# A change to a kernel

A Trainium2 kernel in raw Bass. Each change is traced through the code before it is run; then its result is given, and at the end why.

## The reference

~~~python
import numpy as np
import jax
import jax.numpy as jnp
def _softmax(x, axis=-1):
    return jax.nn.softmax(x, axis=axis)
def _gelu(x):
    return jax.nn.gelu(x, approximate=True)
def _silu(x):
    return jax.nn.silu(x)
def _sigmoid(x):
    return jax.nn.sigmoid(x)
def _layernorm(x, axis=-1, eps=1e-05):
    m = jnp.mean(x, axis=axis, keepdims=True)
    v = jnp.var(x, axis=axis, keepdims=True)
    return (x - m) / jnp.sqrt(v + eps)
def _scatter_add(tgt, idx, src, axis=0):
    return tgt.at[idx].add(src)
def _segment_sum(src, seg, n):
    return jax.ops.segment_sum(src, seg, n)
kernel_name = 'mk_adj_resnorm_d1_adj_r2_6f2131'
def setup_inputs(seed: int=0):
    np.random.seed(seed)
    _w = jnp.asarray
    def _rec_inputs():
        import jax
        import jax.numpy as jnp
        _gk = jax.random.key(seed)
        x = 0.5 + 0.2887 * jax.random.normal(jax.random.fold_in(_gk, 1), (4096, 256), jnp.float32)
        _a = jax.random.bernoulli(jax.random.fold_in(_gk, 2), 0.00195312, (4096, 4096))
        _a = jnp.logical_or(_a, jnp.eye(4096, dtype=bool))
        _af = _a.astype(jnp.float32)
        _af = _af * jax.random.uniform(jax.random.fold_in(_gk, 3), (4096, 4096), jnp.float32, 0.05, 1)
        adj = _af
        return (x, adj)
    x, adj = _rec_inputs()
    def _L0_gnn_setup():
        import jax, jax.numpy as jnp
        import numpy as np
        N = 4096
        IN_C = 256
        OUT_C = 256
        key = jax.random.key(seed)
        k1, k2, k3 = jax.random.split(key, 3)
        adj_matrix = jax.random.uniform(k1, (N, N), dtype=jnp.float32)
        x = jax.random.uniform(k2, (N, IN_C), dtype=jnp.float32)
        weight = jax.random.uniform(k3, (IN_C, OUT_C), dtype=jnp.float32) / 4 - 0.125
        return {'x': x, 'adj_matrix': adj_matrix, 'weight': weight}
    _L0_gnn_all = _L0_gnn_setup()
    _L0_gnn_in = {k: v for k, v in _L0_gnn_all.items() if k in ('weight',)}
    del _L0_gnn_all
    return {'x': x, 'adj': adj, 'L0_gnn_weight': _L0_gnn_in['weight']}
def reference(x, adj, L0_gnn_weight):
    import jax
    import jax.numpy as jnp
    def _L0_gnn_ref(x, adj_matrix, weight):
        import jax, jax.numpy as jnp
        import numpy as np
        N = 4096
        IN_C = 256
        OUT_C = 256
        n = adj_matrix.shape[0]
        deg = jnp.sum(adj_matrix, axis=1)
        dinv = (deg + 1.0) ** (-0.5)
        aug = dinv[:, None] * (adj_matrix + jnp.eye(n, dtype=adj_matrix.dtype)) * dinv[None, :]
        return jax.nn.relu(aug @ x @ weight)
    x = _layernorm(x + _L0_gnn_ref(x, adj, L0_gnn_weight), axis=-1)
    return x
_drawn_inputs = setup_inputs
def setup_inputs(seed=0):
    import zlib
    import numpy as np
    out = dict(_drawn_inputs(seed))
    spreads = {}
    factors = {}
    for name, (base, spread) in spreads.items():
        noise = np.random.default_rng([zlib.crc32(name.encode()), seed]).standard_normal(out[name].shape)
        drawn = base * np.exp(spread * noise) if base else spread * noise
        out[name] = jnp.asarray(drawn.astype(out[name].dtype))
    for name, factor in factors.items():
        out[name] = (out[name] * factor).astype(out[name].dtype)
    return out
~~~

## The kernel

This version passes the check below.

~~~python
import concourse.bass as bass
from concourse import mybir
from contextlib import ExitStack
P = 128
N = 4096
C = 256
CT = C // P
R = 512
T = R // P
B = N // R
BLK = T * R
HALF = BLK // 2
EPS = 1e-5
RAW_SLOTS = 4
SPLIT_SLOTS = 2
NAT_SLOTS = 2
XT_SLOTS = 2
X_SLOTS = 4
EARLY = 3
def tri(k):
    return k * (k + 1) // 2
PHASE1 = tri(B)
TOTAL = B * B
def upper(k):
    return sum(B - 1 - r for r in range(k))
def schedule():
    rows = [(k, tri(k), 0, k + 1) for k in range(B)]
    rows += [(k, PHASE1 + upper(k), k + 1, B - 1 - k) for k in range(B - 1)]
    return rows
def nat_turns(k):
    left, slots = B - 1 - k, k - 1
    turns = [left // slots + (i < left % slots) for i in range(slots)]
    return turns + [0] * (k + 1 - slots)
def build(nc, at, nat, xt, w, x, out):
    f32 = mybir.dt.float32
    f32r = mybir.dt.float32r
    ALU = mybir.AluOpType
    ACT = mybir.ActivationFunctionType
    AX = mybir.AxisListType
    ctx = ExitStack()
    with ctx:
        def sb(name, shape, dt=f32):
            return ctx.enter_context(nc.sbuf_tensor(name, shape, dt))
        def bank(name):
            return ctx.enter_context(nc.psum_tensor(name, [P, 512], f32))
        def sem(name):
            return ctx.enter_context(nc.semaphore(name))
        raw = sb("raw", [P, RAW_SLOTS * BLK + R])
        hi = sb("hi", [P, SPLIT_SLOTS * BLK], f32r)
        lo = sb("lo", [P, SPLIT_SLOTS * BLK], f32r)
        hi_f = hi[:, :].bitcast(f32)
        natx = sb("natx", [P, NAT_SLOTS * BLK])
        y = sb("y", [P, N // P, 2, C], f32r)
        y_f = y[:, :, :, :].bitcast(f32)
        xw = sb("xw", [P, N // P, C])
        colsum = sb("colsum", [P, BLK])
        folded = sb("folded", [P, R])
        xts = sb("xts", [P, XT_SLOTS, CT, R])
        ws = sb("ws", [P, CT, C])
        ones = sb("ones", [P, 1])
        ident = sb("ident", [P, P])
        natsum = sb("natsum", [P, B, T, B])
        natdeg = sb("natdeg", [P, T])
        deg = sb("deg", [P, T])
        root = sb("root", [P, T])
        inv = sb("inv", [P, T])
        tmp = sb("tmp", [P, T])
        dinv = sb("dinv", [P, N // P])
        stats = sb("stats", [P, T, 6])
        moments = sb("moments", [P, T, 2])
        var = sb("var", [P, T])
        rstd = sb("rstd", [P, T])
        zbanks = [[bank(f"z{s}{c}") for c in range(CT)] for s in range(2)]
        side = [bank(f"side{h}") for h in range(2)]
        deg_bank = bank("degsum")
        w_loaded = sem("w_loaded")
        xt_loaded = [sem(f"xt_loaded{s}") for s in range(XT_SLOTS)]
        raw_loaded = [sem(f"raw_loaded{s}") for s in range(RAW_SLOTS)]
        nat_loaded = [sem(f"nat_loaded{s}") for s in range(NAT_SLOTS)]
        x_loaded = [sem(f"x_loaded{s}") for s in range(X_SLOTS)]
        stored = [sem(f"stored{s}") for s in range(X_SLOTS)]
        raw_ready = sem("raw_ready")
        ident_zero = sem("ident_zero")
        ident_ready = sem("ident_ready")
        consts = sem("consts")
        xw_done = sem("xw_done")
        xw_copied = sem("xw_copied")
        diag_ready = sem("diag_ready")
        hi_ready = sem("hi_ready")
        lo_ready = sem("lo_ready")
        halves_used = sem("halves_used")
        summed = sem("summed")
        fold_done = sem("fold_done")
        nat_summed = sem("nat_summed")
        deg_summed = sem("deg_summed")
        var_ready = sem("var_ready")
        root_ready = sem("root_ready")
        dinv_ready = sem("dinv_ready")
        yhi_ready = sem("yhi_ready")
        y_ready = sem("y_ready")
        z_copied = sem("z_copied")
        z_added = sem("z_added")
        turned = sem("turned")
        relu_done = sem("relu_done")
        normed = sem("normed")
        step = sem("step")
        DIAG = [tri(k) + k for k in range(B)]
        ROWS = schedule()
        FINISH = [B - 1] + list(range(B - 1))
        LAST = [ROWS[B - 1 + e][1] + ROWS[B - 1 + e][3] - 1 for e in range(B)]
        SUMMED = [tri(k - 1) + max(j, 1) if k else 0 for k in range(B) for j in range(k + 1)]
        def raw_at(n, a=0, size=BLK):
            return raw[:, bass.ds((n % RAW_SLOTS) * BLK + a, size)]
        def split_at(tensor, n, a=0, size=BLK):
            return tensor[:, bass.ds((n % SPLIT_SLOTS) * BLK + a, size)]
        def zt(k):
            return xw[:, k * T:(k + 1) * T, :].rearrange("p t c -> p (t c)").rearrange(
                "p (c r) -> p c r", c=CT)
        def xslot(e):
            s = e % X_SLOTS
            return natx[:, s * T * C:(s + 1) * T * C].rearrange("p (t c) -> p t c", c=C)
        def relu_slot(e):
            return xts[:, e % XT_SLOTS, :, :].rearrange("p c r -> p (c r)").rearrange(
                "p (t c) -> p t c", c=C)
        def sweep(eng, start, stop, body):
            if stop - start >= 3:
                with eng.Fori(start, stop) as n:
                    body(n)
            else:
                for n in range(start, stop):
                    body(n)
        block = ctx.enter_context(nc.Block())
        @block.sync
        def _(sp):
            sp.dma_start(ws[:, :, :], w).then_inc(w_loaded, 16)
            def load_xt(b):
                if b >= XT_SLOTS:
                    sp.wait_ge(xw_done, 2 * (b - XT_SLOTS) + 2)
                sp.dma_start(xts[:, b % XT_SLOTS, :, :], xt[b]).then_inc(xt_loaded[b % XT_SLOTS], 16)
            def load_raw(n):
                if n >= RAW_SLOTS:
                    sp.wait_ge(lo_ready, 2 * (n - RAW_SLOTS) + 2)
                    if 1 <= n - RAW_SLOTS < tri(EARLY):
                        sp.wait_ge(summed, SUMMED[n - RAW_SLOTS])
                sp.dma_start(raw_at(n), at[n]).then_inc(raw_loaded[n % RAW_SLOTS], 16)
            def load_nat(m):
                if m >= NAT_SLOTS:
                    sp.wait_ge(nat_summed, m - NAT_SLOTS + 1)
                s = m % NAT_SLOTS
                sp.dma_start(natx[:, s * BLK:(s + 1) * BLK], nat[m]).then_inc(nat_loaded[s], 16)
            load_xt(0)
            load_xt(1)
            for k in range(B):
                if k < EARLY:
                    for j in range(k + 1):
                        load_raw(tri(k) + j)
                    for i in range(B - 1 - k):
                        load_nat(upper(k) + i)
                        if k == 0 and i + XT_SLOTS < B:
                            load_xt(i + XT_SLOTS)
                else:
                    m = upper(k)
                    for j, turns in enumerate(nat_turns(k)):
                        load_raw(tri(k) + j)
                        for _ in range(turns):
                            load_nat(m)
                            m += 1
            sp.wait_ge(nat_summed, upper(B))
            def load_x(e):
                if e >= X_SLOTS:
                    sp.wait_ge(stored[e % X_SLOTS], 16 * (e // X_SLOTS))
                sp.dma_start(xslot(e), x[FINISH[e]]).then_inc(x_loaded[e % X_SLOTS], 16)
            def store(e):
                sp.wait_ge(normed, T * (e + 1))
                sp.dma_start(out[FINISH[e]], xslot(e)).then_inc(stored[e % X_SLOTS], 16)
            for e in range(X_SLOTS):
                load_x(e)
            n = PHASE1
            for e in range(B):
                stop = min(TOTAL, LAST[e] + RAW_SLOTS + 5)
                for i in range(n, stop):
                    load_raw(i)
                n = max(n, stop)
                store(e)
                if e + X_SLOTS < B:
                    load_x(e + X_SLOTS)
            for s in range(X_SLOTS):
                sp.wait_ge(stored[s], 16 * len(range(s, B, X_SLOTS)))
        @block.gpsimd
        def _(pool):
            nc.gpsimd.memset(ident[:, :], 0.0).then_inc(ident_zero, 1)
            pool.wait_ge(ident_zero, 1)
            nc.gpsimd.affine_select(out=ident[:, :], in_=ident[:, :], compare_op=ALU.not_equal, fill=1.0,
                                    base=0, pattern=[[-1, P]], channel_multiplier=1).then_inc(ident_ready, 1)
            with pool.Fori(0, TOTAL // RAW_SLOTS) as i:
                for s in range(RAW_SLOTS):
                    pool.wait_ge(raw_loaded[s], 16 * (i + 1))
                    pool.sem_inc(raw_ready, 1)
        @block.scalar
        def _(act):
            def round_hi(n):
                act.wait_ge(raw_ready, n + 1)
                for h in range(2):
                    if not isinstance(n, int) or n >= SPLIT_SLOTS:
                        act.wait_ge(halves_used, 2 * (n - SPLIT_SLOTS) + h + 1)
                    nc.scalar.activation(split_at(hi, n, h * HALF, HALF), raw_at(n, h * HALF, HALF),
                                         ACT.Copy).then_inc(hi_ready, 1)
            def round_diag(k):
                act.wait_ge(diag_ready, k + 1)
                round_hi(DIAG[k])
            def sum_nat(k, i):
                m = upper(k) + i
                s = m % NAT_SLOTS
                act.wait_ge(nat_loaded[s], 16 * (m // NAT_SLOTS + 1))
                if m == 0:
                    act.wait_ge(consts, 1)
                for t in range(T):
                    a = natx[:, s * BLK + t * R:s * BLK + (t + 1) * R]
                    last = nc.scalar.activation(a, a, ACT.Copy, accum_out=natsum[:, k, t, i:i + 1])
                last.then_inc(nat_summed, 1)
            def copy_xw(b):
                for h in range(2):
                    act.wait_ge(xw_done, 2 * b + h + 1)
                    nc.scalar.activation(xw[:, b * T + 2 * h:b * T + 2 * h + 2, :], side[h][:, :],
                                         ACT.Copy).then_inc(xw_copied, 1)
            def take_root(i, src):
                act.wait_ge(var_ready, i + 1)
                nc.scalar.activation(root[:, :], src[:, :], ACT.Sqrt).then_inc(root_ready, 1)
            def hi_of_y(k):
                act.wait_ge(dinv_ready, k + 1)
                for t in range(k * T, (k + 1) * T):
                    nc.scalar.activation(y[:, t, 0, :], xw[:, t, :], ACT.Copy,
                                         scale=dinv[:, t:t + 1]).then_inc(yhi_ready, 1)
            def copy_z(k):
                act.wait_ge(halves_used, 2 * DIAG[k] + 2)
                act.wait_ge(y_ready, k + 1)
                for c in range(CT):
                    last = nc.scalar.activation(zt(k)[:, c, :], zbanks[k % 2][c][:, :], ACT.Copy)
                last.then_inc(z_copied, 1)
            def relu(e):
                k = FINISH[e]
                if e >= XT_SLOTS:
                    act.wait_ge(var_ready, B + e - XT_SLOTS + 1)
                for t in range(T):
                    act.wait_ge(turned, T * e + t // 2 * 2 + 2)
                    nc.scalar.activation(relu_slot(e)[:, t, :], side[t // 2][:, t % 2 * C:(t % 2 + 1) * C],
                                         ACT.Relu, scale=dinv[:, k * T + t:k * T + t + 1]).then_inc(relu_done, 1)
            for k in range(B):
                n0 = tri(k)
                if k == 0:
                    for i in range(B):
                        copy_xw(i)
                        if i < B - 1:
                            sum_nat(0, i)
                elif k < EARLY:
                    round_hi(n0)
                    copy_z(k - 1)
                    sweep(act, n0 + 1, n0 + k, round_hi)
                    for i in range(B - 1 - k):
                        sum_nat(k, i)
                else:
                    i = 0
                    for j, turns in enumerate(nat_turns(k)[:k]):
                        if turns or j < 2:
                            round_hi(n0 + j)
                            first = j + 1
                        if j == 1:
                            copy_z(k - 1)
                        for _ in range(turns):
                            sum_nat(k, i)
                            i += 1
                    sweep(act, n0 + first, n0 + k, round_hi)
                take_root(k, deg)
                hi_of_y(k)
                round_diag(k)
            n = PHASE1
            for e in range(B):
                stop = min(TOTAL, LAST[e] + 3)
                if e == 0:
                    round_hi(n)
                    copy_z(B - 1)
                    n += 1
                sweep(act, n, stop, round_hi)
                n = max(n, stop)
                relu(e)
                stop = min(TOTAL, LAST[e] + 4)
                sweep(act, n, stop, round_hi)
                n = max(n, stop)
                take_root(B + e, var)
        @block.vector
        def _(dve):
            chain = [0]
            def link(instruction):
                chain[0] += 1
                instruction.then_inc(step, 1)
                dve.wait_ge(step, chain[0])
            nc.vector.memset(ones[:, :], 1.0)
            nc.vector.memset(natsum[:, :, :, :], 0.0).then_inc(consts, 1)
            def add_identity(k):
                n = DIAG[k]
                dve.wait_ge(raw_ready, n + 1)
                if k == 0:
                    dve.wait_ge(ident_ready, 1)
                s = n % RAW_SLOTS * BLK
                a = raw[:, s:s + T * (R + P)].rearrange("p (u c) -> p u c", u=T)[:, :, 0:P]
                nc.vector.tensor_tensor(a, a, ident[:, :].unsqueeze(1).broadcast_to([P, T, P]),
                                        ALU.add).then_inc(diag_ready, 1)
                dve.wait_ge(diag_ready, k + 1)
            def sum_first(k):
                n0 = tri(k)
                if k == 1:
                    add_identity(k)
                dve.wait_ge(raw_ready, n0 + 2)
                nc.vector.tensor_tensor(colsum[:, :], raw_at(n0), raw_at(n0 + 1), ALU.add).then_inc(summed, 1)
            def sum_next(k):
                def body(n):
                    dve.wait_ge(raw_ready, n + 1)
                    dve.wait_ge(summed, n - k - 1)
                    nc.vector.tensor_tensor(colsum[:, :], colsum[:, :], raw_at(n), ALU.add).then_inc(summed, 1)
                return body
            def fold(k):
                src = raw_at(0) if k == 0 else colsum[:, :]
                if k:
                    dve.wait_ge(summed, tri(k))
                link(nc.vector.tensor_tensor(colsum[:, 0:HALF], src[:, 0:HALF], src[:, HALF:BLK], ALU.add))
                if k:
                    dve.wait_ge(deg_summed, k)
                nc.vector.tensor_tensor(folded[:, :], colsum[:, 0:R], colsum[:, R:2 * R],
                                        ALU.add).then_inc(fold_done, 1)
            def take_half(n, h):
                dve.wait_ge(hi_ready, 2 * n + h + 1)
                nc.vector.tensor_tensor(split_at(lo, n, h * HALF, HALF), raw_at(n, h * HALF, HALF),
                                        split_at(hi_f, n, h * HALF, HALF), ALU.subtract).then_inc(lo_ready, 1)
            def take_lo(n):
                take_half(n, 0)
                take_half(n, 1)
            def refine(d, result):
                link(nc.vector.reciprocal(inv[:, :], root[:, :]))
                link(nc.vector.scalar_tensor_tensor(out=tmp[:, :], in0=inv[:, :], scalar=-0.5, in1=inv[:, :],
                                                    op0=ALU.mult, op1=ALU.mult))
                link(nc.vector.tensor_tensor(tmp[:, :], tmp[:, :], d, ALU.mult))
                return nc.vector.scalar_tensor_tensor(out=result, in0=tmp[:, :], scalar=1.5, in1=inv[:, :],
                                                      op0=ALU.add, op1=ALU.mult)
            def scale_factors(k):
                dve.wait_ge(nat_summed, upper(k + 1))
                link(nc.vector.tensor_reduce(natdeg[:, :], natsum[:, k, :, :], AX.X, ALU.add))
                dve.wait_ge(deg_summed, k + 1)
                nc.vector.tensor_tensor(deg[:, :], deg_bank[:, 0:T], natdeg[:, :], ALU.add).then_inc(var_ready, 1)
                dve.wait_ge(root_ready, k + 1)
                dve.wait_ge(var_ready, k + 1)
                refine(deg[:, :], dinv[:, k * T:(k + 1) * T]).then_inc(dinv_ready, 1)
            def lo_of_y(k):
                dve.wait_ge(dinv_ready, k + 1)
                for t in range(k * T, (k + 1) * T):
                    dve.wait_ge(yhi_ready, t + 1)
                    last = nc.vector.scalar_tensor_tensor(out=y[:, t, 1, :], in0=xw[:, t, :],
                                                          scalar=dinv[:, t:t + 1], in1=y_f[:, t, 0, :],
                                                          op0=ALU.mult, op1=ALU.subtract)
                last.then_inc(y_ready, 1)
            def add_z(e):
                g = B - 1 + e
                a = zt(FINISH[e])
                dve.wait_ge(halves_used, 2 * LAST[e] + 2)
                dve.wait_ge(z_copied, FINISH[e] + 1)
                for c in range(CT):
                    last = nc.vector.tensor_tensor(a[:, c, :], a[:, c, :], zbanks[g % 2][c][:, :], ALU.add)
                last.then_inc(z_added, 1)
            def residual(e, tiles):
                xe = xslot(e)
                dve.wait_ge(x_loaded[e % X_SLOTS], 16 * (e // X_SLOTS + 1))
                for t in tiles:
                    dve.wait_ge(relu_done, T * e + t + 1)
                    link(nc.vector.tensor_tensor(xe[:, t, :], xe[:, t, :], relu_slot(e)[:, t, :], ALU.add))
                    link(nc.vector.bn_stats(stats[:, t, :], xe[:, t, :]))
                    last = nc.vector.bn_aggr(moments[:, t, :], stats[:, t, :])
                if T - 1 in tiles:
                    link(last)
                    nc.vector.tensor_scalar(var[:, :], moments[:, :, 1], EPS, None, ALU.add).then_inc(var_ready, 1)
            def normalise(e):
                xe = xslot(e)
                dve.wait_ge(root_ready, B + e + 1)
                dve.wait_ge(var_ready, B + e + 1)
                link(refine(var[:, :], rstd[:, :]))
                for t in range(T):
                    nc.vector.tensor_scalar(xe[:, t, :], xe[:, t, :], moments[:, t, 0:1], rstd[:, t:t + 1],
                                            ALU.subtract, ALU.mult).then_inc(normed, 1)
            for k in range(B):
                n0 = tri(k)
                if k == 0:
                    add_identity(0)
                    fold(0)
                elif k == 1:
                    take_lo(n0)
                    sum_first(1)
                    fold(1)
                elif k == 2:
                    take_lo(n0)
                    sum_first(2)
                    take_lo(n0 + 1)
                    add_identity(2)
                    sum_next(2)(n0 + 2)
                    fold(2)
                else:
                    sum_first(k)
                    take_lo(n0)
                    sum_next(k)(n0 + 2)
                    def middle(n, following=sum_next(k)):
                        take_lo(n)
                        following(n + 2)
                    sweep(dve, n0 + 1, n0 + k - 2, middle)
                    take_lo(n0 + k - 2)
                    add_identity(k)
                    sum_next(k)(n0 + k)
                    fold(k)
                    take_lo(n0 + k - 1)
                scale_factors(k)
                lo_of_y(k)
                take_lo(n0 + k)
            n = PHASE1
            for e in range(B):
                for after, attend in ((1, add_z), (2, lambda e: residual(e, (0, 1))),
                                      (3, lambda e: residual(e, (2, 3))), (4, normalise)):
                    if e == 0 and after == 1:
                        take_lo(n)
                        n += 1
                        continue
                    stop = min(TOTAL, LAST[e] + after + 1)
                    sweep(dve, n, stop, take_lo)
                    n = max(n, stop)
                    attend(e)
        @block.tensor
        def _(pe):
            def multiply_x(b):
                s = b % XT_SLOTS
                if b == 0:
                    pe.wait_ge(w_loaded, 16)
                pe.wait_ge(xt_loaded[s], 16 * (b // XT_SLOTS + 1))
                for h in range(2):
                    if b:
                        pe.wait_ge(xw_copied, 2 * (b - 1) + h + 1)
                    for q in range(2):
                        t = 2 * h + q
                        for c in range(CT):
                            last = nc.tensor.matmul(side[h][:, q * C:(q + 1) * C],
                                                    xts[:, s, c, t * P:(t + 1) * P], ws[:, c, :],
                                                    start=(c == 0), stop=(c == CT - 1))
                    last.then_inc(xw_done, 1)
            def sum_degrees(k):
                pe.wait_ge(fold_done, k + 1)
                if k == 0:
                    pe.wait_ge(consts, 1)
                else:
                    pe.wait_ge(var_ready, k)
                for t in range(T):
                    last = nc.tensor.matmul(deg_bank[:, t:t + 1], folded[:, t * P:(t + 1) * P], ones[:, :],
                                            start=True, stop=True)
                last.then_inc(deg_summed, 1)
            def multiply(g, n, j, first, last):
                z = zbanks[g % 2]
                if first and 2 <= g < B + 2:
                    pe.wait_ge(z_copied, g - 1)
                elif first and g >= B + 2:
                    pe.wait_ge(z_added, g - B - 1)
                pe.wait_ge(y_ready, j + 1)
                for h in range(2):
                    pe.wait_ge(lo_ready, 2 * n + h + 1)
                    for u in range(h * T // 2, (h + 1) * T // 2):
                        a = n % SPLIT_SLOTS * BLK + u * R
                        opens, closes = first and u == 0, last and u == T - 1
                        for c in range(CT):
                            y_hi = y[:, j * T + u, 0, c * P:(c + 1) * P]
                            y_lo = y[:, j * T + u, 1, c * P:(c + 1) * P]
                            nc.tensor.matmul(z[c][:, :], y_hi, hi[:, a:a + R], start=opens, stop=False)
                            nc.tensor.matmul(z[c][:, :], y_hi, lo[:, a:a + R], start=False, stop=False)
                            done = nc.tensor.matmul(z[c][:, :], y_lo, hi[:, a:a + R], start=False, stop=closes)
                    done.then_inc(halves_used, 1)
            def turn_back(e):
                k = FINISH[e]
                if e:
                    pe.wait_ge(z_added, e)
                    pe.wait_ge(relu_done, T * e)
                else:
                    pe.wait_ge(z_copied, B)
                    pe.wait_ge(xw_copied, 2 * B)
                for t in range(T):
                    for c in range(CT):
                        a = t % 2 * C + c * P
                        last = nc.tensor.transpose(side[t // 2][:, a:a + P], zt(k)[:, c, t * P:(t + 1) * P],
                                                   ident[:, :])
                    last.then_inc(turned, 1)
            for b in range(B):
                multiply_x(b)
            for g, (k, n0, j0, count) in enumerate(ROWS):
                for i in range(count):
                    if g < B and i == (k if k < EARLY else k - 1):
                        sum_degrees(k)
                    multiply(g, n0 + i, j0 + i, i == 0, i == count - 1)
                    for e in range(B):
                        if n0 + i == LAST[e] + 1:
                            turn_back(e)
            turn_back(B - 1)
def kernel(x, adj, L0_gnn_weight):
    import numpy as np
    import concourse.bacc as bacc
    from concourse.bass_utils import run_bass_kernel_spmd
    x, adj, weight = (np.asarray(a) for a in (x, adj, L0_gnn_weight))
    blocks = adj.reshape(B, T, P, B, T, P)
    lower = [(k, j) for k in range(B) for j in range(k + 1)]
    higher = [(k, j) for k in range(B) for j in range(k + 1, B)]
    at = np.stack([blocks[k, :, :, j].transpose(3, 2, 0, 1).reshape(P, BLK) for k, j in lower + higher])
    nat = np.stack([blocks[k, :, :, j].transpose(1, 0, 2, 3).reshape(P, BLK) for k, j in higher])
    xt = np.ascontiguousarray(x.reshape(B, R, 2, P).transpose(0, 3, 2, 1))
    xn = np.ascontiguousarray(x.reshape(B, T, P, C).transpose(0, 2, 1, 3))
    wn = np.ascontiguousarray(weight.reshape(2, P, C).transpose(1, 0, 2))
    nc = bacc.Bacc("TRN2", target_bir_lowering=False, num_devices=1)
    arrays = {"in_at": at, "in_nat": nat, "in_xt": xt, "in_w": wn, "in_x": xn}
    aps = [nc.dram_tensor(name, a.shape, mybir.dt.from_np(a.dtype), kind="ExternalInput").ap()
           for name, a in arrays.items()]
    aps.append(nc.dram_tensor("out", xn.shape, mybir.dt.float32, kind="ExternalOutput").ap())
    build(nc, *aps)
    r = run_bass_kernel_spmd(nc, [arrays], core_ids=[0])
    got = r.results[0]["out"]
    return np.ascontiguousarray(got.transpose(0, 2, 1, 3)).reshape(N, C)
~~~

## The check

Each version is built for the chip and then run in the instruction-level simulator with its race detector on. The run must end, and the outputs must be finite and agree with the reference within bounds. A version can fail by a data race, a semaphore race, a deadlock, NaN or inf, wrong values, a read of memory that it has not written, or a refusal by the build. The simulator fills memory that was never written with NaN and refuses most reads of bytes that still belong to an earlier tile.

## Change 1, to the kernel above

~~~diff
--- before.py
+++ after.py
@@ -17,15 +17,21 @@
 XT_SLOTS = 2
 X_SLOTS = 4
 EARLY = 3
-def tri(k):
-    return k * (k + 1) // 2
-PHASE1 = tri(B)
+def low(k):
+    return max(k + 1, 2)
+def start(k):
+    return sum(low(r) for r in range(k))
+def upper(k):
+    return sum(B - low(r) for r in range(k))
+PHASE1 = start(B)
 TOTAL = B * B
-def upper(k):
-    return sum(B - 1 - r for r in range(k))
+ORDER = [3, 6, 2, 5, 1, 4, 0]
 def schedule():
-    rows = [(k, tri(k), 0, k + 1) for k in range(B)]
-    rows += [(k, PHASE1 + upper(k), k + 1, B - 1 - k) for k in range(B - 1)]
+    rows = [(k, start(k), 0, low(k)) for k in range(B)]
+    n = PHASE1
+    for k in ORDER:
+        rows.append((k, n, low(k), B - low(k)))
+        n += B - low(k)
     return rows
 def nat_turns(k):
     left, slots = B - 1 - k, k - 1
@@ -62,13 +68,13 @@
         natsum = sb("natsum", [P, B, T, B])
         natdeg = sb("natdeg", [P, T])
         deg = sb("deg", [P, T])
-        root = sb("root", [P, T])
+        root = sb("root", [P, 2, T])
         inv = sb("inv", [P, T])
         tmp = sb("tmp", [P, T])
         dinv = sb("dinv", [P, N // P])
-        stats = sb("stats", [P, T, 6])
-        moments = sb("moments", [P, T, 2])
-        var = sb("var", [P, T])
+        stats = sb("stats", [P, 2, T, 6])
+        moments = sb("moments", [P, 2, T, 2])
+        var = sb("var", [P, 2, T])
         rstd = sb("rstd", [P, T])
         zbanks = [[bank(f"z{s}{c}") for c in range(CT)] for s in range(2)]
         side = [bank(f"side{h}") for h in range(2)]
@@ -104,11 +110,11 @@
         relu_done = sem("relu_done")
         normed = sem("normed")
         step = sem("step")
-        DIAG = [tri(k) + k for k in range(B)]
+        DIAG = [start(k) + k for k in range(B)]
         ROWS = schedule()
-        FINISH = [B - 1] + list(range(B - 1))
+        FINISH = [B - 1] + ORDER
         LAST = [ROWS[B - 1 + e][1] + ROWS[B - 1 + e][3] - 1 for e in range(B)]
-        SUMMED = [tri(k - 1) + max(j, 1) if k else 0 for k in range(B) for j in range(k + 1)]
+        SUMMED = [start(k) - k + max(j, 1) for k in range(B) for j in range(low(k))]
         def raw_at(n, a=0, size=BLK):
             return raw[:, bass.ds((n % RAW_SLOTS) * BLK + a, size)]
         def split_at(tensor, n, a=0, size=BLK):
@@ -140,7 +146,7 @@
             def load_raw(n):
                 if n >= RAW_SLOTS:
                     sp.wait_ge(lo_ready, 2 * (n - RAW_SLOTS) + 2)
-                    if 1 <= n - RAW_SLOTS < tri(EARLY):
+                    if n - RAW_SLOTS < start(EARLY):
                         sp.wait_ge(summed, SUMMED[n - RAW_SLOTS])
                 sp.dma_start(raw_at(n), at[n]).then_inc(raw_loaded[n % RAW_SLOTS], 16)
             def load_nat(m):
@@ -152,16 +158,16 @@
             load_xt(1)
             for k in range(B):
                 if k < EARLY:
-                    for j in range(k + 1):
-                        load_raw(tri(k) + j)
-                    for i in range(B - 1 - k):
+                    for j in range(low(k)):
+                        load_raw(start(k) + j)
+                    for i in range(B - low(k)):
+                        if k == 0:
+                            load_xt(i + XT_SLOTS)
                         load_nat(upper(k) + i)
-                        if k == 0 and i + XT_SLOTS < B:
-                            load_xt(i + XT_SLOTS)
                 else:
                     m = upper(k)
                     for j, turns in enumerate(nat_turns(k)):
-                        load_raw(tri(k) + j)
+                        load_raw(start(k) + j)
                         for _ in range(turns):
                             load_nat(m)
                             m += 1
@@ -225,7 +231,7 @@
                                          ACT.Copy).then_inc(xw_copied, 1)
             def take_root(i, src):
                 act.wait_ge(var_ready, i + 1)
-                nc.scalar.activation(root[:, :], src[:, :], ACT.Sqrt).then_inc(root_ready, 1)
+                nc.scalar.activation(root[:, i % 2, :], src, ACT.Sqrt).then_inc(root_ready, 1)
             def hi_of_y(k):
                 act.wait_ge(dinv_ready, k + 1)
                 for t in range(k * T, (k + 1) * T):
@@ -246,18 +252,20 @@
                     nc.scalar.activation(relu_slot(e)[:, t, :], side[t // 2][:, t % 2 * C:(t % 2 + 1) * C],
                                          ACT.Relu, scale=dinv[:, k * T + t:k * T + t + 1]).then_inc(relu_done, 1)
             for k in range(B):
-                n0 = tri(k)
+                n0 = start(k)
                 if k == 0:
-                    for i in range(B):
-                        copy_xw(i)
-                        if i < B - 1:
-                            sum_nat(0, i)
+                    copy_xw(0)
+                    copy_xw(1)
+                    for i in range(B - low(0)):
+                        sum_nat(0, i)
+                        copy_xw(i + 2)
                 elif k < EARLY:
                     round_hi(n0)
-                    copy_z(k - 1)
-                    sweep(act, n0 + 1, n0 + k, round_hi)
-                    for i in range(B - 1 - k):
+                    for i in range(B - low(k)):
                         sum_nat(k, i)
+                        if k == 2 and i == 1:
+                            round_hi(n0 + 1)
+                            copy_z(0)
                 else:
                     i = 0
                     for j, turns in enumerate(nat_turns(k)[:k]):
@@ -265,28 +273,29 @@
                             round_hi(n0 + j)
                             first = j + 1
                         if j == 1:
-                            copy_z(k - 1)
+                            copy_z(k - 2 if k == EARLY else k - 1)
+                            if k == EARLY:
+                                copy_z(k - 1)
                         for _ in range(turns):
                             sum_nat(k, i)
                             i += 1
                     sweep(act, n0 + first, n0 + k, round_hi)
-                take_root(k, deg)
+                take_root(k, deg[:, :])
                 hi_of_y(k)
                 round_diag(k)
+                if k == 0:
+                    round_hi(1)
             n = PHASE1
-            for e in range(B):
-                stop = min(TOTAL, LAST[e] + 3)
-                if e == 0:
-                    round_hi(n)
+            for busy in sorted({PHASE1, *(n + 2 for n in LAST), *(n + 3 for n in LAST)}):
+                sweep(act, n, min(busy + 1, TOTAL), round_hi)
+                n = busy + 1
+                if busy == PHASE1:
                     copy_z(B - 1)
-                    n += 1
-                sweep(act, n, stop, round_hi)
-                n = max(n, stop)
-                relu(e)
-                stop = min(TOTAL, LAST[e] + 4)
-                sweep(act, n, stop, round_hi)
-                n = max(n, stop)
-                take_root(B + e, var)
+                for e in range(B):
+                    if busy == LAST[e] + 3:
+                        take_root(B + e, var[:, e % 2, :])
+                    if busy == LAST[e] + 2:
+                        relu(e)
         @block.vector
         def _(dve):
             chain = [0]
@@ -307,8 +316,8 @@
                                         ALU.add).then_inc(diag_ready, 1)
                 dve.wait_ge(diag_ready, k + 1)
             def sum_first(k):
-                n0 = tri(k)
-                if k == 1:
+                n0 = start(k)
+                if k < 2:
                     add_identity(k)
                 dve.wait_ge(raw_ready, n0 + 2)
                 nc.vector.tensor_tensor(colsum[:, :], raw_at(n0), raw_at(n0 + 1), ALU.add).then_inc(summed, 1)
@@ -319,10 +328,8 @@
                     nc.vector.tensor_tensor(colsum[:, :], colsum[:, :], raw_at(n), ALU.add).then_inc(summed, 1)
                 return body
             def fold(k):
-                src = raw_at(0) if k == 0 else colsum[:, :]
-                if k:
-                    dve.wait_ge(summed, tri(k))
-                link(nc.vector.tensor_tensor(colsum[:, 0:HALF], src[:, 0:HALF], src[:, HALF:BLK], ALU.add))
+                dve.wait_ge(summed, SUMMED[start(k + 1) - 1])
+                link(nc.vector.tensor_tensor(colsum[:, 0:HALF], colsum[:, 0:HALF], colsum[:, HALF:BLK], ALU.add))
                 if k:
                     dve.wait_ge(deg_summed, k)
                 nc.vector.tensor_tensor(folded[:, :], colsum[:, 0:R], colsum[:, R:2 * R],
@@ -334,8 +341,10 @@
             def take_lo(n):
                 take_half(n, 0)
                 take_half(n, 1)
-            def refine(d, result):
-                link(nc.vector.reciprocal(inv[:, :], root[:, :]))
+            def refine(i, d, result):
+                dve.wait_ge(root_ready, i + 1)
+                dve.wait_ge(var_ready, i + 1)
+                link(nc.vector.reciprocal(inv[:, :], root[:, i % 2, :]))
                 link(nc.vector.scalar_tensor_tensor(out=tmp[:, :], in0=inv[:, :], scalar=-0.5, in1=inv[:, :],
                                                     op0=ALU.mult, op1=ALU.mult))
                 link(nc.vector.tensor_tensor(tmp[:, :], tmp[:, :], d, ALU.mult))
@@ -346,9 +355,7 @@
                 link(nc.vector.tensor_reduce(natdeg[:, :], natsum[:, k, :, :], AX.X, ALU.add))
                 dve.wait_ge(deg_summed, k + 1)
                 nc.vector.tensor_tensor(deg[:, :], deg_bank[:, 0:T], natdeg[:, :], ALU.add).then_inc(var_ready, 1)
-                dve.wait_ge(root_ready, k + 1)
-                dve.wait_ge(var_ready, k + 1)
-                refine(deg[:, :], dinv[:, k * T:(k + 1) * T]).then_inc(dinv_ready, 1)
+                refine(k, deg[:, :], dinv[:, k * T:(k + 1) * T]).then_inc(dinv_ready, 1)
             def lo_of_y(k):
                 dve.wait_ge(dinv_ready, k + 1)
                 for t in range(k * T, (k + 1) * T):
@@ -370,29 +377,29 @@
                 dve.wait_ge(x_loaded[e % X_SLOTS], 16 * (e // X_SLOTS + 1))
                 for t in tiles:
                     dve.wait_ge(relu_done, T * e + t + 1)
-                    link(nc.vector.tensor_tensor(xe[:, t, :], xe[:, t, :], relu_slot(e)[:, t, :], ALU.add))
-                    link(nc.vector.bn_stats(stats[:, t, :], xe[:, t, :]))
-                    last = nc.vector.bn_aggr(moments[:, t, :], stats[:, t, :])
+                    last = nc.vector.tensor_tensor(xe[:, t, :], xe[:, t, :], relu_slot(e)[:, t, :], ALU.add)
+                link(last)
+                for t in tiles:
+                    last = nc.vector.bn_stats(stats[:, e % 2, t, :], xe[:, t, :])
+                link(last)
+                for t in tiles:
+                    last = nc.vector.bn_aggr(moments[:, e % 2, t, :], stats[:, e % 2, t, :])
+                link(last)
                 if T - 1 in tiles:
-                    link(last)
-                    nc.vector.tensor_scalar(var[:, :], moments[:, :, 1], EPS, None, ALU.add).then_inc(var_ready, 1)
+                    nc.vector.tensor_scalar(var[:, e % 2, :], moments[:, e % 2, :, 1], EPS, None, ALU.add).then_inc(var_ready, 1)
             def normalise(e):
                 xe = xslot(e)
-                dve.wait_ge(root_ready, B + e + 1)
-                dve.wait_ge(var_ready, B + e + 1)
-                link(refine(var[:, :], rstd[:, :]))
+                link(refine(B + e, var[:, e % 2, :], rstd[:, :]))
                 for t in range(T):
-                    nc.vector.tensor_scalar(xe[:, t, :], xe[:, t, :], moments[:, t, 0:1], rstd[:, t:t + 1],
+                    nc.vector.tensor_scalar(xe[:, t, :], xe[:, t, :], moments[:, e % 2, t, 0:1], rstd[:, t:t + 1],
                                             ALU.subtract, ALU.mult).then_inc(normed, 1)
             for k in range(B):
-                n0 = tri(k)
-                if k == 0:
-                    add_identity(0)
-                    fold(0)
-                elif k == 1:
-                    take_lo(n0)
-                    sum_first(1)
-                    fold(1)
+                n0 = start(k)
+                if k < 2:
+                    if k:
+                        take_lo(n0)
+                    sum_first(k)
+                    fold(k)
                 elif k == 2:
                     take_lo(n0)
                     sum_first(2)
@@ -416,18 +423,22 @@
                 scale_factors(k)
                 lo_of_y(k)
                 take_lo(n0 + k)
+                if k == 0:
+                    take_lo(1)
             n = PHASE1
-            for e in range(B):
-                for after, attend in ((1, add_z), (2, lambda e: residual(e, (0, 1))),
-                                      (3, lambda e: residual(e, (2, 3))), (4, normalise)):
-                    if e == 0 and after == 1:
-                        take_lo(n)
-                        n += 1
-                        continue
-                    stop = min(TOTAL, LAST[e] + after + 1)
-                    sweep(dve, n, stop, take_lo)
-                    n = max(n, stop)
-                    attend(e)
+            for busy in sorted({n + after for n in LAST for after in (1, 2, 3, 4)}):
+                sweep(dve, n, min(busy + 1, TOTAL), take_lo)
+                n = busy + 1
+                for e in range(1, B):
+                    if busy == LAST[e] + 1:
+                        add_z(e)
+                for e in range(B):
+                    if busy == LAST[e] + 2:
+                        residual(e, (0, 1))
+                    elif busy == LAST[e] + 3:
+                        residual(e, (2, 3))
+                    elif busy == LAST[e] + 4:
+                        normalise(e)
         @block.tensor
         def _(pe):
             def multiply_x(b):
@@ -492,7 +503,9 @@
                 multiply_x(b)
             for g, (k, n0, j0, count) in enumerate(ROWS):
                 for i in range(count):
-                    if g < B and i == (k if k < EARLY else k - 1):
+                    if g == 0:
+                        sum_degrees(i)
+                    elif 2 <= g < B and i == (k if k < EARLY else k - 1):
                         sum_degrees(k)
                     multiply(g, n0 + i, j0 + i, i == 0, i == count - 1)
                     for e in range(B):
@@ -505,10 +518,10 @@
     from concourse.bass_utils import run_bass_kernel_spmd
     x, adj, weight = (np.asarray(a) for a in (x, adj, L0_gnn_weight))
     blocks = adj.reshape(B, T, P, B, T, P)
-    lower = [(k, j) for k in range(B) for j in range(k + 1)]
-    higher = [(k, j) for k in range(B) for j in range(k + 1, B)]
-    at = np.stack([blocks[k, :, :, j].transpose(3, 2, 0, 1).reshape(P, BLK) for k, j in lower + higher])
-    nat = np.stack([blocks[k, :, :, j].transpose(1, 0, 2, 3).reshape(P, BLK) for k, j in higher])
+    stream = [(k, j0 + i) for k, _, j0, count in schedule() for i in range(count)]
+    summed_only = [(k, j) for k in range(B) for j in range(low(k), B)]
+    at = np.stack([blocks[k, :, :, j].transpose(3, 2, 0, 1).reshape(P, BLK) for k, j in stream])
+    nat = np.stack([blocks[k, :, :, j].transpose(1, 0, 2, 3).reshape(P, BLK) for k, j in summed_only])
     xt = np.ascontiguousarray(x.reshape(B, R, 2, P).transpose(0, 3, 2, 1))
     xn = np.ascontiguousarray(x.reshape(B, T, P, C).transpose(0, 2, 1, 3))
     wn = np.ascontiguousarray(weight.reshape(2, P, C).transpose(1, 0, 2))
~~~

### Trace

1. The hunks, in order.
- `low`, `start`, `upper`, `ORDER` and `schedule` redefine the tile stream. Row 0 gains tile (0,1) in phase 1.
- `root`, `stats`, `moments` and `var` gain a parity axis.
- `DIAG`, `FINISH` and `SUMMED` are re-derived.
- SP: the `summed` guard now covers tiles below `start(EARLY)`, and the xt load precedes the nat load.
- Scalar: `take_root` writes `root[:, i % 2, :]`. `copy_z(0)` moves into k=2 and `copy_z(1)` into k=3. Phase 2 becomes a sorted `busy` loop.
- Vector: `fold`, `refine`, `residual` and `normalise` are reworked, row 0 sums two tiles, and phase 2 is a `busy` loop.
- PE: `sum_degrees(1)` runs inside row 0.
- Host: `stream` and `summed_only` replace `lower` and `higher`.

2. Numbers. `low` = 2,2,3,4,5,6,7,8; `start` = 0,2,4,7,11,16,22,29, PHASE1 = 37; `upper` = 0,6,12,17,21,24,26,27,27. Since 37+27 = 64, TOTAL holds. DIAG = 0,3,6,10,15,21,28,36. Phase 2 rows begin at 37,41,42,47,49,55,58, so LAST = 36,40,41,46,48,54,57,63 and FINISH = 7,3,6,2,5,1,4,0. The host builds `at` from the same `schedule()`, and `nat` with j ≥ `low(k)`, which matches `upper(k) + i`. No `tri` call is left.

3. Do the `summed` counts agree? Row 0 gives 1, row 1 gives 2, row 2 gives 3 and 4. SUMMED starts 1,1,2,2,3,3,4. `sum_next` waits for `n - k - 1`: k=2, n=6 waits for 3 (three done); k=3, n=9 waits for 5 (4+1); k=4, n=13 waits for 8 (7+1). `fold(7)` waits for 29, and 1+1+2+...+7 = 29. All counts agree.

4. Is a raw slot overwritten too early? Tile 4 replaces tile 0 after `lo_ready` 2 and `summed` 1; tile 8 replaces 4 after `lo_ready` 10 and `summed` 3; tile 10 replaces 6 after 14 and 4. From tile 7 on there is no `summed` wait, but Vector issues `sum_first(3)` before `take_lo(7)`, and each `sum_next` precedes its tile's `take_lo`. The Vector queue is strict FIFO, so `lo_ready` stands behind the sum.

5. Start of the kernel. SP issues xt(2) after `xw_done` 2, nat(0), xt(3) after 4, nat(1), xt(4) after 6. PE needs `copy_xw(1)` for `multiply_x(2)`, and Scalar performs it before any `sum_nat`. nat(2) needs `nat_summed` 1, from `sum_nat(0,0)`, already free to run. `copy_xw(i + 2)` ends at 7. No cycle.

6. Rows 0 and 1. Scalar rounds tiles 0, 1, then 2 (halves_used 2), sums nat 6..11, takes root 1, and rounds tile 3 (halves_used 4). PE does `sum_degrees(0)`, tile 0, `sum_degrees(1)`, tile 1. Tile 1 needs `y_ready` 2. Vector after tile 1's lo does `take_lo(2)`, `sum_first(1)`, `fold(1)` (deg_summed 1), `scale_factors(1)` (deg_summed 2). PE's `sum_degrees(1)` needs `fold_done` 2 and `var_ready` 1, neither depending on tile 1's product. Row 1 then runs in the other z banks. It proceeds.

7. `copy_z(0)` waits only for `2 * DIAG[0] + 2` = 2 halves, yet row 0 now ends at tile 1, needing 4. Can Scalar read `z0` during PE's writes? It is reached after `round_hi(n0 + 1)`, tile 5, whose waits are `2 * (5 - 2) + h + 1` = 7 and 8. Those come earlier in the same instruction stream, so tiles 1 and 3 are complete. PE enters row 2's bank only after `z_copied` 1. The weak wait is covered by `round_hi(5)`.

8. Could that placement hang? Tile 5 loads after `lo_ready` 4; nat 12 and 13 load after raw 6, which needs `lo_ready` 6. None needs `copy_z(0)`. At k=3, `round_hi(8)` waits for 14 halves, tile 6 of row 2, which needs only z_copied 1. Then `copy_z(1)` and `copy_z(2)` free rows 3 and 4. `copy_z(1)` overwrites xw after `y_ready` 2. The order of copies remains 0,1,2.

9. Short rows in phase 2, the tightest at tiles 41 to 44. PE: tile 41 (z_copied 8), `turn_back(1)` (z_added 1, relu_done 4); tile 42 (z_added 1), `turn_back(2)` (z_added 2, relu_done 8). Vector: at 41 lo and `add_z(1)` (82 halves, tile 40); at 42 lo, `add_z(2)` (84 halves, tile 41), then `residual(1, (0, 1))`. Scalar: at 42 round and `relu(1)` (turned 8). At 43 Scalar does `take_root(9)` first, needing `var_ready` 10; Vector's first work at 43 is `residual(1, (2, 3))`, which supplies it. Then come `relu(2)` and `residual(2, (0, 1))`. At 44 Vector does `normalise(1)` and then `residual(2, (2, 3))`, which frees Scalar's `take_root(10)`. No cycle appears.

10. The other pairs. At 49 Vector does `add_z(4)` (tile 48, lo already taken) before `residual(3, (2, 3))`, while Scalar waits for `var_ready` 12; PE needs only z_added 3 for tile 49. At 58 `add_z(6)` precedes `normalise(5)`, and tile 58 needs z_added 5. The end uses 64 to 67 with an empty range, and `turn_back(7)` stands after the loops. Scalar's busy values 65 and 66 round 61..63, and then a negative range does nothing.

11. Parity buffers. `var[:, 0, :]` for e=2 is written at 44, after `normalise(0)` at 40 had waited for root_ready; for e=4 at 51, after `normalise(2)` at 45. `root[i % 2]` is rewritten only after `var_ready` i+1, which follows the reciprocal of i-2. `relu_slot(e)` is guarded by `B + e - XT_SLOTS + 1`, the var of e-2. `side` waits for `relu_done` T*e.

12. In `residual`, `link(last)` follows the last of two instructions; is the earlier one covered? The pair sits on Vector's strict FIFO, and waiting for the last completion covers both before `bn_stats` and `bn_aggr`. The link after `bn_aggr` covers `var`. Operands keep [P,T], [P,6] and [P,2] shapes.

13. SP in phase 2. Before `store(1)` it loads 45..48, waiting for lo of tile 44; `normalise(1)` comes directly after that. Before `store(3)` it loads up to 54, lo 50, and `normalise(3)` is at 50. `store(5)` loads up to 62, lo 58, and `normalise(5)` is at 58. x slot 0 for e=4 is requested after `store(0)`, ahead of 50. SBUF growth is 160 bytes per partition, on about 204,700 against about 212,800.

14. Weighing: every count and cycle closed. The riskiest access is `copy_z(0)` reading `z0` behind a wait of 2, closed by `round_hi(n0 + 1)` just before it. The forecast is a pass, with leftover risk in an unnoticed ordering of phase 2.

Verdict before the run: it passes the check (chance of passing: 88 in 100).

### Result

The version passed the check.

## Why change 1 passed

A near version deadlocked:

~~~text
DeadlockException: Deadlock detected!
simulate(): machine quiescent with 11 timeline(s) still parked — deadlock:
  Core 0: DVE waits for ACT, ACT waits for PE, PE waits for DVE.
  The program has branches, so an instruction said to be still to come may never run.
  Core 0: DVE is stuck at I-1851 (TensorTensor, kernel.py:342): hi_ready (Sem124) is 88 and must be >= 89. ACT I-947 (Activation, kernel.py:212) would add 1, but comes 5 instructions after I-938, where ACT is stuck; 21 more instructions would add to it.
[cut]
~~~

From that version to this one (the hunks that bear on the fault; 4 others are left out):

~~~diff
--- before.py
+++ after.py
@@ -69,11 +69,11 @@
         natdeg = sb("natdeg", [P, T])
         deg = sb("deg", [P, T])
-        root = sb("root", [P, T])
+        root = sb("root", [P, 2, T])
         inv = sb("inv", [P, T])
         tmp = sb("tmp", [P, T])
         dinv = sb("dinv", [P, N // P])
-        stats = sb("stats", [P, T, 6])
-        moments = sb("moments", [P, T, 2])
-        var = sb("var", [P, T])
+        stats = sb("stats", [P, 2, T, 6])
+        moments = sb("moments", [P, 2, T, 2])
+        var = sb("var", [P, 2, T])
         rstd = sb("rstd", [P, T])
         zbanks = [[bank(f"z{s}{c}") for c in range(CT)] for s in range(2)]
@@ -287,17 +287,14 @@
                     round_hi(1)
             n = PHASE1
-            for e in range(B):
-                stop = min(TOTAL, LAST[e] + 3)
-                if e == 0:
-                    round_hi(n)
+            for busy in sorted({PHASE1, *(n + 2 for n in LAST), *(n + 3 for n in LAST)}):
+                sweep(act, n, min(busy + 1, TOTAL), round_hi)
+                n = busy + 1
+                if busy == PHASE1:
                     copy_z(B - 1)
-                    n += 1
-                sweep(act, n, stop, round_hi)
-                n = max(n, stop)
-                relu(e)
-                stop = min(TOTAL, LAST[e] + 4)
-                sweep(act, n, stop, round_hi)
-                n = max(n, stop)
-                take_root(B + e, var)
+                for e in range(B):
+                    if busy == LAST[e] + 3:
+                        take_root(B + e, var[:, e % 2, :])
+                    if busy == LAST[e] + 2:
+                        relu(e)
         @block.vector
         def _(dve):
@@ -384,18 +381,16 @@
                 link(last)
                 for t in tiles:
-                    last = nc.vector.bn_stats(stats[:, t, :], xe[:, t, :])
+                    last = nc.vector.bn_stats(stats[:, e % 2, t, :], xe[:, t, :])
                 link(last)
                 for t in tiles:
-                    last = nc.vector.bn_aggr(moments[:, t, :], stats[:, t, :])
+                    last = nc.vector.bn_aggr(moments[:, e % 2, t, :], stats[:, e % 2, t, :])
                 link(last)
                 if T - 1 in tiles:
-                    nc.vector.tensor_scalar(var[:, :], moments[:, :, 1], EPS, None, ALU.add).then_inc(var_ready, 1)
+                    nc.vector.tensor_scalar(var[:, e % 2, :], moments[:, e % 2, :, 1], EPS, None, ALU.add).then_inc(var_ready, 1)
             def normalise(e):
                 xe = xslot(e)
-                dve.wait_ge(root_ready, B + e + 1)
-                dve.wait_ge(var_ready, B + e + 1)
-                link(refine(var[:, :], rstd[:, :]))
+                link(refine(B + e, var[:, e % 2, :], rstd[:, :]))
                 for t in range(T):
-                    nc.vector.tensor_scalar(xe[:, t, :], xe[:, t, :], moments[:, t, 0:1], rstd[:, t:t + 1],
+                    nc.vector.tensor_scalar(xe[:, t, :], xe[:, t, :], moments[:, e % 2, t, 0:1], rstd[:, t:t + 1],
                                             ALU.subtract, ALU.mult).then_inc(normed, 1)
             for k in range(B):
@@ -432,15 +427,17 @@
                     take_lo(1)
             n = PHASE1
-            for e in range(B):
-                for after, attend in ((1, add_z), (2, lambda e: residual(e, (0, 1))),
-                                      (3, lambda e: residual(e, (2, 3))), (4, normalise)):
-                    if e == 0 and after == 1:
-                        take_lo(n)
-                        n += 1
-                        continue
-                    stop = min(TOTAL, LAST[e] + after + 1)
-                    sweep(dve, n, stop, take_lo)
-                    n = max(n, stop)
-                    attend(e)
+            for busy in sorted({n + after for n in LAST for after in (1, 2, 3, 4)}):
+                sweep(dve, n, min(busy + 1, TOTAL), take_lo)
+                n = busy + 1
+                for e in range(1, B):
+                    if busy == LAST[e] + 1:
+                        add_z(e)
+                for e in range(B):
+                    if busy == LAST[e] + 2:
+                        residual(e, (0, 1))
+                    elif busy == LAST[e] + 3:
+                        residual(e, (2, 3))
+                    elif busy == LAST[e] + 4:
+                        normalise(e)
         @block.tensor
         def _(pe):
~~~

The risky place is phase 2, where ROWS has short rows: `LAST[1]` is 40 and `LAST[2]` is 41.

The near version's Vector loop finished one row before starting the next. With `stop = min(TOTAL, LAST[e] + after + 1)`, `normalise(1)` came after the lo of tile 44, and `add_z(2)` came only after that. The message matches: `hi_ready` 88 means that tiles 0 to 43 are rounded, and 89 is the first half of tile 44. Scalar likely stood in `relu(2)`, at `act.wait_ge(turned, ...)`, ahead of `round_hi(44)`. PE likely stood in `turn_back(2)`, at `pe.wait_ge(z_added, e)`. The `add_z(2)` that it needed lay behind Vector's wait for tile 44.

The new loop sorts the work by tile. At `busy == LAST[e] + 1`, `add_z(2)` runs after the lo of tile 42 and before `residual(1, (0, 1))`, so PE can turn row 2 back. Rows now overlap: `residual(2, (0, 1))` runs at 43, before `normalise(1)` at 44. The `e % 2` axis keeps row 1's `moments` intact.

The deciding rule comes from the code: each engine meets its waits in program order, so an increment must not stand behind a wait that depends on it.

The trace in hindsight. The forecast was right. Step 9 decided it. It places `add_z(2)` at 42, needing 84 halves, with `turn_back(2)` and `relu(2)` behind it, and gives row 1's second residual before row 2's first at 43. These numbers recount correctly.

Step 10 has one false statement: "The end uses 64 to 67 with an empty range". The value before 64 is 61, so at 64 Vector sweeps tiles 62 and 63. Only 65 to 67 are empty.

Step 14 ranks `copy_z(0)` as riskiest. Its cover by `round_hi(5)`, waiting for 7 and 8, is real, but the near run broke at the short rows of step 9. The pass settles the leftover doubt about phase 2's ordering in the simulator only; a chip was not run.

To carry over. When a reordered schedule creates rows shorter than the trailing work of the previous row, list each engine's waits by tile. Check that the increment which frees the next row does not stand behind a later tile's wait, and that per-row buffers survive the overlap.
